# A change to a kernel

A Trainium2 kernel in raw Bass. Each change is traced through the code before it is run; then its result is given, and at the end why.

## The kernel

This version passes the check below. Parts that the changes do not touch are left out, as marked.

~~~python
from contextlib import ExitStack
import concourse.bass as bass
from concourse import mybir
F32 = mybir.dt.float32
F32R = mybir.dt.float32r
I32 = mybir.dt.int32
U32 = mybir.dt.uint32
ALU = mybir.AluOpType
ACT = mybir.ActivationFunctionType
AX = mybir.AxisListType
P = 128
BANK = 512
EPS = 1e-5
class Steps:
    def __init__(self, sem, names):
        self.sem, self.names = sem, names
    def at(self, run, name):
        return self.sem, run * len(self.names) + self.names.index(name) + 1
# ... lines 19 to 28 left out
def build(nc, x, ctx, lnm_g, lnm_b, lnl_g, lnl_b, Wq, Wkv, Wout, rw, rb, w1, w2, cq, ckv, cc, Wr, Wg, Wu, Wd, out):
    B, S, D = x.shape
    M = ctx.shape[1]
# ... lines 32 to 34 left out
    E = rw.shape[1]
    F_B = w2.shape[1]
    F_D = Wd.shape[1]
    HC = 16
    DC = D // HC
    TPB = S // P
    NT = B * TPB
# ... lines 42 to 44 left out
    N = B * S
    ROW = D + 2
    TILES_B = (N - E) // P + E
    TILES_D = (2 * N - E) // P + E
    KNOWN = [(B - 1, B), (2, 3, B)]
    FIRST = [(0, *(-(-((w + 1) * k * S - E * (P - 1)) // P) - w for k in KNOWN[w][:-1])) for w in range(2)]
    EARLY = [FIRST[0][1], FIRST[1][1]]
# ... lines 52 to 57 stand in the diff
    with ExitStack() as stack:
        def sb(name, *shape, dt=F32):
            return stack.enter_context(nc.sbuf_tensor(name, [P, *shape], dt))
        def sem(name):
            return stack.enter_context(nc.semaphore(name))
        X = sb("X", NT, D)
        NRM = sb("NRM", TPB, ROW)
        WC = sb("WC", 4, D)
# ... lines 66 to 72 left out
        IDENT = sb("IDENT", P)
# ... lines 74 to 96 left out
        PSUMS = sb("PSUMS", 2, 2, S)
# ... lines 98 to 104 left out
        RW = sb("RW", 2, E)
        RB = sb("RB", E)
        RBT = RB[:, :].unsqueeze(1).broadcast_to([P, TPB, E])
# ... lines 108 to 121 stand in the diff
        ROW_OF = sb("ROW_OF", TILES_D, dt=I32)
        DONE = sb("DONE", E)
# ... lines 124 to 131 stand in the diff
            def sb1(name, *shape):
                return first.enter_context(nc.sbuf_tensor(name, [P, *shape], F32R))
            WH = sb1("WH", 3, INNER)
# ... lines 135 to 139 left out
            KH = sb1("KH", 2, S)
            KL = sb1("KL", 2, S)
# ... lines 142 to 148 stand in the diff
        TAB8 = sb("TAB8", E, E)
        LINROW = sb("LINROW", 2, TILES_D)
        WS = sb("WS", 2, 2, BANK)
        YS = sb("YS", 8, P)
        CMASK = sb("CMASK", HC)
        CMASK4 = sb("CMASK4", 4)
        CTREP = PT[:, 0, 2, :].rearrange("p (b c k) -> p b c k", b=B, c=4)
        C_BUFS = PTC[:, :, :, :].rearrange("p a b n -> p (a b n)")
        KBD = C_BUFS[:, 0:B * P].rearrange("p (b h k) -> p b h k", b=B, h=4)
        TOPC = C_BUFS[:, BANK:2 * BANK].rearrange("p (t c n) -> p t c n", t=TPB, c=4)
        TOPROWC = C_BUFS[:, 2 * BANK:3 * BANK]
        MINUSC = C_BUFS[:, 3 * BANK:3 * BANK + P]
        VBD = C_BUFS[:, 3 * BANK + P:3 * BANK + P + B * 32].rearrange("p (b n) -> p b n", b=B)
        SUMBD = C_BUFS[:, 3 * BANK + P + B * 32:3 * BANK + P + (B + 1) * 32]
        PSUM = stack.enter_context(nc.psum_tensor("PSUM", [P, 8, BANK], F32))
# ... lines 164 to 166 left out
        INTS = [PSUMS[:, 0, i, 0:E * NT].bitcast(I32) for i in range(2)]
        TOKEN_INTS = PSUMS[:, 0, 0, E * NT:E * NT + NT].bitcast(I32)
        NORMS = [BIG[:, 2, i * TPB * ROW:(i + 1) * TPB * ROW] for i in range(2 * B - 1)]
        NORM = [NORMS[b].rearrange("p (t n) -> p t n", t=TPB) for b in range(B)]
        NORM2 = [NORMS[B + b].rearrange("p (t n) -> p t n", t=TPB) for b in range(B - 1)] + [NRM[:, :, :]]
        FEAT = [OT[:, b, :] for b in range(B)]
        QT = [NORMS[b][:, 0:S] for b in range(B)]
        OC = PSUMS[:, :, 0, :]
# ... lines 175 to 181 stand in the diff
        ld_ctx, ld_g, ld_wq, ld_wk, ld_wv, ld_wout, ld_r, ld_c = (
            sem(f"ld_{n}") for n in ("ctx", "g", "wq", "wk", "wv", "wout", "r", "c"))
        s_gt, s_gk = sem("gains_turned"), sem("gains_kept")
        ld_w1, ld_w2, ld_d1, ld_d2 = (sem(f"ld_{n}") for n in ("w1", "w2", "d1", "d2"))
        cleared = [sem("cleared_b"), sem("cleared_d")]
        s_sent = [[sem(f"rows_{w}{i}") for i in "01"] for w in "bd"]
        s_x = [sem(f"list_tile_{i}") for i in range(8)]
# ... lines 189 to 196 stand in the diff
        runs = ["ctx", ("a", 0)]
        for b in range(B):
            runs += [("a", b + 1)] * (b + 1 < B) + [("r0", b - 1)] * (b > 0)
        runs += [("r0", B - 1)]
        RUN_OF = {name: i for i, name in enumerate(runs)}
        LN = Steps(sem("ln"), ["stats", "aggr"])
        LNP = Steps(sem("ln_pool"), ["eps", "less", "rstd", "bias"])
        s_nrm = sem("normed")
        LNB = [Steps(sem(f"ln_{b}"), ["stats", "aggr"]) for b in range(B)]
        LNBP = [Steps(sem(f"ln_pool_{b}"), ["eps", "less", "rstd", "bias"]) for b in range(B)]
# ... lines 207 to 211 left out
        TURN_OF = {name: i + 1 for i, name in enumerate(turns)}
        s_tr = sem("lane_turned")
        CTD = Steps(sem("ctx_dve"), ["ct", "low", "raw"])
        s_cth = sem("ctx_high")
        XTD = Steps(sem("features_dve"), ["feat", "low"])
# ... lines 217 to 236 left out
        RD0 = Steps(sem("route_b_dve"), R0)
        RP0 = Steps(sem("route_b_pe"), ["logits", "count"])
        s_re0 = sem("route_b_exp")
        RD1 = [Steps(sem(f"route_d_dve{b}"), R1) for b in range(B)]
        RP1 = [Steps(sem(f"route_d_pe{b}"), ["turn", "logits", "count"]) for b in range(B)]
        RA1 = [Steps(sem(f"route_d_act{b}"), ["xf", "exp"]) for b in range(B)]
        s_copied = sem("row_copies")
        TABLES = Steps(sem("tables"), ["has", "used", "mul", "shift", "incl", "incl2", "passed", "moved", "row", "row_of",
                                       "exp", "w_of"])
# ... lines 246 to 253 stand in the diff
        CMASKS = Steps(sem("masks"), ["one", "from", "head", "topc", "minus0", "minus1", "minus2", "minus3", "minus4"])
        CD = Steps(sem("kv_dve"), ["wk", "ctrep", "krep", "vrep", "mask4"])
        CP = Steps(sem("kv_pe"), ["k", "v"])
        s_kb, s_vb = sem("kb"), sem("vb")
        s_taken = [sem("taken_b"), sem("taken_d")]
        CPP = [Steps(sem(f"c_pe{b}"), ["turn", "q", "top", "topturn", "scores", "sums", "pv", "made"]) for b in range(B)]
        CPA = [Steps(sem(f"c_act{b}"), ["feat", "q", "toprow", "exp0", "exp1"]) for b in range(B)]
        CPD = [Steps(sem(f"c_dve{b}"), ["top0", "top1", "rec", "normed"]) for b in range(B)]
        s_cadd = sem("c_added")
        TAKES_BANKS = {"values", "context_values", "qk", "top", "max_turn", "scores", "context_scores", "context_sums", "spread", "out", "a_turn", "r0_turn", "r0_logits", "r0_run"}
        ITERATION = (
            "E A B PC CA0 C CA1 O0 ADD CS V qk p0 p1 t0 s0 t1 p2 t2 D s1 t3 p3 t4 P0 P2 s2 s3 rows mt O1 OUT "
# ... lines 266 to 269 left out
        for g in range(2 * B):
            put(GROUP * g + GROUP - 1, "CS", "context_scores", g)
            for half in range(2 if g < 2 * B - 1 else 0):
                put(GROUP * (g + 1) + 1, "PC", "context_sums", (g, half))
                put(GROUP * (g + 1) + 1, f"CA{half}", "context_add", (g, half))
# ... lines 275 to 325 left out
        last = 2 * B - 1
        for at in ITERATION:
# ... lines 328 to 374 left out
        def stage(which):
            FF, tiles = (F_B, TILES_B) if which == 0 else (F_D, TILES_D)
            return FF, tiles, 0 if which == 0 else TILES_B
# ... lines 378 to 384 left out
        def tile_banks(which, j):
            if which == 0:
                return (3 if j == 1 else 7, (2, 0)[j % 2], (6, 5)[j % 2]) if j < EARLY[0] else (6 + j % 2, (2, 0)[j % 2], 4 + j % 2)
            return (6, 5)[j % 2] if j < 4 else (7, 5)[j % 2], j % 3, (6, 4)[j % 2]
        def fetched(g):
            return s_x[g % 8], 16 * (g // 8 + 1)
        def scattered(g):
            return s_y[g % 8], 16 * (g // 8 + 1)
        def sync_program(sp):
# ... lines 394 to 396 left out
            for i, v in enumerate((lnl_g, lnl_b, lnm_g, lnm_b)):
# ... lines 398 to 403 left out
            sp.dma_start(RW[:, 0, :], rw).then_inc(ld_r, 16)
            sp.dma_start(RW[:, 1, :], Wr).then_inc(ld_r, 16)
# ... lines 406 to 412 stand in the diff
                    sp.dma_start(view[:, a:z, :], EMPTY[:, :].unsqueeze(1).broadcast_to([P, z - a, ROW])).then_inc(cleared[which], 16)
            sp.wait_ge(*CTD.at(0, "raw"))
            sp.wait_ge(s_vctx, 1)
# ... lines 416 to 421 stand in the diff
            sp.wait_ge(s_vp, B * KT)
            for c in range(F_B // P):
# ... lines 424 to 432 left out
            for which in range(2):
                FF, n_tiles, before = stage(which)
                for j in range(n_tiles):
                    if j in FIRST[which]:
                        sp.wait_ge(*table_made(which, j, "row_of"))
# ... lines 438 to 447 stand in the diff
                sp.wait_ge(s_vb, B + 1)
                if which == 1:
                    sp.wait_ge(*CPP[B - 1].at(0, "pv"))
                for k in range(which + 1):
                    for b in range(B):
                        sp.dma_start(PT[:, 2 * k, b, :].rearrange("p (t n) -> p t n", t=TPB),
                                     RES[which][k * N + b * S:k * N + (b + 1) * S, :].rearrange("(p t) n -> p t n", p=P)
                                     ).then_inc(s_back[k][b], 16)
                if which == 0:
                    sp.wait_ge(s_dn, TILES_B)
                    for i, w in enumerate((Wg, Wu)):
# ... lines 459 to 467 left out
        def pool_program(pool):
            pool.memset(IDENT[:, :], 0.0).then_inc(CONST.sem, 1)
            pool.wait_ge(*CONST.at(0, "ident0"))
            pool.affine_select(out=IDENT[:, :], in_=IDENT[:, :], compare_op=ALU.not_equal, fill=1.0, base=0,
                               pattern=[[-1, P]], channel_multiplier=1).then_inc(CONST.sem, 1)
# ... lines 473 to 480 stand in the diff
                pool.memset(MINUS_F, 0.0).then_inc(CONST.sem, 1)
                pool.memset(ROWS_F[:, :, :], 1.0).then_inc(CONST.sem, 1)
                pool.memset(SPREAD_F, 0.0).then_inc(CONST.sem, 1)
                for k in range(2):
                    pool.wait_ge(*CONST.at(0, f"minus{k}"))
                    pool.affine_select(out=MINUS_F, in_=MINUS_F, compare_op=ALU.not_equal, fill=-1.0, base=-64 * k,
                                       pattern=[[0, P]], channel_multiplier=1).then_inc(CONST.sem, 1)
                pool.wait_ge(*CONST.at(0, "rows0"))
                pool.memset(ROWS_F[:, 0:GROUP, 0:GROUP], 0.0).then_inc(CONST.sem, 1)
                pool.wait_ge(*CONST.at(0, "rows1"))
# ... lines 491 to 494 left out
                pool.wait_ge(*CONST.at(0, "rows_c0"))
                pool.affine_select(out=ROWS_F[:, GROUP, 0:GROUP], in_=ROWS_F[:, GROUP, 0:GROUP], compare_op=ALU.is_ge, fill=0.0,
                                   base=0, pattern=[[-M, GROUP]], channel_multiplier=1).then_inc(CONST.sem, 1)
# ... lines 498 to 504 stand in the diff
                    pool.wait_ge(*CONST.at(0, f"spread{k}"))
                    for p in range(GROUP):
                        for half in range(2):
                            part = SPREAD_F[:, p, 64 * half:64 * half + 64]
                            last = pool.affine_select(out=part, in_=part, compare_op=ALU.not_equal, fill=1.0,
                                                      base=-(64 * k + 32 * half + p), pattern=[[0, 64]], channel_multiplier=1)
                    last.then_inc(CONST.sem, 1)
                for i in range(E):
                    last = pool.memset(TIE[:, :, i:i + 1], float(E - i))
                last.then_inc(CONST.sem, 1)
                pool.wait_ge(*CONST.at(0, "ones"))
                pool.affine_select(out=LOWER[:, :], in_=ONES[:, :], compare_op=ALU.is_gt, fill=0.0, base=0, pattern=[[1, P]],
                                   channel_multiplier=-1).then_inc(CONST.sem, 1)
                pool.memset(INCL[:, :, :], 1.0).then_inc(CONST.sem, 1)
                pool.wait_ge(*CONST.at(0, "incl0"))
                pool.affine_select(out=INCL[:, :, :], in_=INCL[:, :, :], compare_op=ALU.is_ge, fill=0.0, base=0,
                                   pattern=[[1, E], [-1, E]], channel_multiplier=0).then_inc(CONST.sem, 1)
                for which in range(2):
                    for i in range(E):
                        last = pool.memset(RUN[:, which, 0, i:i + 1], float(i * N))
                last.then_inc(CONST.sem, 1)
                pool.memset(NEXT[:, E - 1:E], float(N)).then_inc(CONST.sem, 1)
            def scale_and_bias(lane, made, normed, run, j, n, twice=False):
# ... lines 528 to 530 left out
                if twice:
                    pool.tensor_scalar(RSTD[:, j, 0:n], MV[:, j, 0:n, 1], 1.0 + EPS, EPS * EPS, ALU.mult, ALU.add).then_inc(made.sem, 1)
                else:
                    pool.tensor_scalar(RSTD[:, j, 0:n], MV[:, j, 0:n, 1], EPS, None, ALU.add).then_inc(made.sem, 1)
                pool.tensor_scalar(NMR[:, j, 0:n], MV[:, j, 0:n, 0], -1.0, None, ALU.mult).then_inc(made.sem, 1)
# ... lines 536 to 538 left out
                pool.tensor_tensor(NMR[:, j, 0:n], NMR[:, j, 0:n], RSTD[:, j, 0:n], ALU.mult).then_inc(made.sem, 1)
            def send(which, b, rows, parts):
                for k, t in parts:
                    pool.indirect_dma_start(
                        LIST[which], bass.IndirectOffsetOnAxis(ap=SLOT[:, b % 2, k, t:t + 1].bitcast(U32), axis=0),
# ... lines 544 to 553 stand in the diff
            constants()
            for name, a, place, banks in order_a:
                if name == "a_rstd":
                    scale_and_bias(LN, LNP, s_nrm, RUN_OF["a", a], 0, TPB, twice=True)
# ... lines 558 to 564 stand in the diff
                    i, kt = a
                    pool.wait_ge(s_exp, SCORED[name, a])
                    if i == 0:
# ... lines 568 to 572 left out
                    pool.tensor_tensor(PSUMS[:, i % 2], PTT[:, i % 2, 0] if kt == 1 else PSUMS[:, i % 2], PTT[:, i % 2, kt],
                                       ALU.add).then_inc(s_ps, 1)
                elif name == "masks":
                    pool.wait_ge(s_sc, len(scored))
                    pool.memset(CMASK[:, :], 1.0).then_inc(CMASKS.sem, 1)
                    pool.wait_ge(*CMASKS.at(0, "one"))
                    pool.affine_select(out=CMASK[:, :], in_=CMASK[:, :], compare_op=ALU.is_ge, fill=0.0, base=0,
                                       pattern=[[-DC, HC]], channel_multiplier=1).then_inc(CMASKS.sem, 1)
                    pool.wait_ge(*CMASKS.at(0, "from"))
                    pool.affine_select(out=CMASK[:, :], in_=CMASK[:, :], compare_op=ALU.is_ge, fill=0.0, base=DC - 1,
                                       pattern=[[DC, HC]], channel_multiplier=-1).then_inc(CMASKS.sem, 1)
# ... lines 584 to 587 left out
                    for c in range(4):
                        pool.wait_ge(*CMASKS.at(0, f"minus{c}"))
                        pool.affine_select(out=MINUSC.rearrange("p (h k) -> p h k", h=4), in_=MINUSC.rearrange("p (h k) -> p h k", h=4),
                                           compare_op=ALU.not_equal, fill=-1.0, base=-32 * c, pattern=[[-1, 4], [0, M]],
                                           channel_multiplier=1).then_inc(CMASKS.sem, 1)
                    pool.tensor_copy(SUMBD.rearrange("p (h d) -> p h d", h=4),
                                     ROWS_F[:, GROUP, 0:4].unsqueeze(2).broadcast_to([P, 4, DC])).then_inc(s_vb, 1)
                elif name == "kv_spread":
                    pool.wait_ge(*CD.at(0, "mask4"))
                    for b in range(B):
                        pool.tensor_tensor(KBD[:, b, :, :], CMASK4[:, :].unsqueeze(2).broadcast_to([P, 4, M]),
                                           KREP[:, b * M:(b + 1) * M].unsqueeze(1).broadcast_to([P, 4, M]), ALU.mult).then_inc(s_kb, 1)
                        pool.tensor_tensor(VBD[:, b, :].rearrange("p (h d) -> p h d", h=4),
                                           ROWS_F[:, GROUP, 0:4].unsqueeze(2).broadcast_to([P, 4, DC]),
                                           VREP[:, b, :].unsqueeze(1).broadcast_to([P, 4, DC]), ALU.mult).then_inc(s_vb, 1)
                elif name == "ev":
                    scatter(0, a)
            for j in range(EARLY[0], TILES_B):
                scatter(0, j)
            for name, a in order_c:
                if name == "c_scale":
                    scale_and_bias(LNB[a], LNBP[a], s_nrmb[a], 0, a, TPB)
# ... lines 610 to 616 stand in the diff
                elif name == "r_back":
                    send(1, a, [NORM[a], NORM2[a]], [(1, t) for t in range(TPB)])
            for j in range(TILES_D):
                scatter(1, j)
        def scalar_program(act):
# ... lines 622 to 628 left out
            def nrm(t):
                return NRM[:, t, 0:D]
            normalise(RUN_OF["ctx"], 1, lambda t: CTX, lambda t: CTXN, 1)
            def round_weights(w, ld):
                act.wait_ge(ld, 16)
                act.activation(WH[:, w, :], WA[:, w * INNER:(w + 1) * INNER], ACT.Copy).then_inc(s_wh, 1)
            def round_context_keys(part):
                act.wait_ge(s_kc, part + 1)
                act.activation(KCH[:, part * GROUP:(part + 1) * GROUP, :].rearrange("p n m -> p (n m)"), PSUM[:, 7 - part, :],
                               ACT.Copy).then_inc(s_kch, 1)
            def keep_weights(which, j):
                FF, n_tiles, before = stage(which)
                g = before + j
                if j in FIRST[which]:
                    act.wait_ge(*table_made(which, j, "w_of"))
                if j == 0:
                    act.wait_ge(*((ld_w1, 48) if which == 0 else (ld_d1, 32)))
# ... lines 646 to 659 stand in the diff
                if which == 0:
                    keep_weights(which, first)
                    keep_weights(which, first + 1)
                for j in range(first, n_tiles):
                    silu(which, j)
                    if j + 2 < n_tiles:
# ... lines 666 to 668 left out
            act.activation(CTH[:, :], CT, ACT.Copy).then_inc(s_cth, 1)
            round_weights(0, ld_wq)
            normalise(RUN_OF["a", 0], 0, x_of(0), nrm, TPB)
            def split_features(b):
# ... lines 673 to 677 left out
                act.activation(XTH[:, k, :], XT[:, :], ACT.Copy).then_inc(s_xth, 1)
# ... lines 679 to 681 left out
            act.wait_ge(*CONST.at(0, "minus2"))
            act.activation(MINUS[:, :], MINUS_F, ACT.Copy).then_inc(s_const_r, 1)
            for name, a, place, banks in order_a:
                if name == "values":
# ... lines 686 to 689 left out
                    act.activation(V[:, b % 2, kt, :].rearrange("p (a n) -> p a n", a=2), PSUM[:, place:place + 2, :],
                                   ACT.Copy).then_inc(s_v, 1)
                elif name == "context_values":
                    act.wait_ge(s_vctx, 1)
                    act.activation(VC[:, :, :, :].rearrange("p (a b) g n -> p a (b g n)", a=2), PSUM[:, place:place + 2, :],
                                   ACT.Copy).then_inc(s_vc, 1)
                elif name == "context_keys":
                    round_context_keys(a)
                elif name == "spread_rounded":
                    act.wait_ge(*CONST.at(0, "spread"))
                    act.activation(SPREAD[:, :, :], SPREAD_F, ACT.Copy).then_inc(s_const_r, 1)
                elif name == "qk":
# ... lines 702 to 704 left out
                    act.activation(QH[:, a % 2, :], PSUM[:, place, :], ACT.Copy).then_inc(s_qkh, 1)
                    act.activation(KH[:, a % 2, :], PSUM[:, place + 1, :], ACT.Copy).then_inc(s_qkh, 1)
                    if a >= GROUP:
                        act.wait_ge(s_sc, context_of(a // GROUP - 1))
                    act.activation(QF[:, a % GROUP, :], PSUM[:, place, :], ACT.Copy).then_inc(s_qkh, 1)
                elif name == "max_turn":
# ... lines 711 to 713 left out
                    act.activation(TOPROW[:, a % GROUP, :], PSUM[:, place, :], ACT.Copy).then_inc(s_toprow, 1)
# ... lines 715 to 731 left out
                elif name == "pv" and a[1] == KT - 1:
# ... lines 733 to 736 left out
                    act.activation(OT[:, i % OTS, :], PSUM[:, 6, :], ACT.Copy).then_inc(s_ot, 1)
                elif name == "one_over" and a[1] == 0:
# ... lines 739 to 742 left out
                    act.activation(REC[0:64, :], PSUM[0:64, 7, :], ACT.Copy).then_inc(s_half, 1)
                elif name == "one_over" and a[1] == 3:
# ... lines 745 to 748 left out
                    act.activation(RECS[0:64, :], REC[0:64, :], ACT.Copy).then_inc(s_rech, 1)
# ... lines 750 to 769 left out
            for name, a in order_c:
                if name == "c_norm":
                    normalise(0, a, x_of(a), lambda t: NORM[a][:, t, 0:D], TPB, LNBP[a], s_nrmb[a])
                elif name == "c_feat":
                    act.wait_ge(*CPP[a].at(0, "turn"))
                    act.activation(FEAT[a], PSUM[:, 6, :], ACT.Copy).then_inc(CPA[a].sem, 1)
                elif name == "c_q":
                    act.wait_ge(*CPP[a].at(0, "q"))
                    act.activation(QT[a], PSUM[:, 6, :], ACT.Copy).then_inc(CPA[a].sem, 1)
                elif name == "c_topturn":
# ... lines 780 to 782 left out
                    act.activation(TOPROWC, PSUM[:, 6, :], ACT.Copy).then_inc(CPA[a].sem, 1)
# ... lines 784 to 790 left out
                elif name == "r_norm":
                    normalise(1, a, x_of(a), lambda t: NORM[a][:, t, 0:D], TPB, LNBP[a], s_nrmb[a])
                elif name == "r_turn":
                    act.wait_ge(*RP1[a].at(0, "turn"))
# ... lines 795 to 803 stand in the diff
                elif name == "ew":
                    keep_weights(1, a)
# ... lines 806 to 808 left out
        def vector_program(dve):
            def x_of(b):
                return lambda t: X[:, b * TPB + t, :]
            def features(b, bank):
# ... lines 813 to 819 left out
                dve.tensor_scalar(XT[:, :], PSUM[:, bank, :], GAINS[:, 0:1], GAINS[:, 1:2], ALU.mult, ALU.add).then_inc(XTD.sem, 1)
# ... lines 821 to 850 left out
            dve.tensor_scalar(CT, PSUM[:, 7, 0:P], GAINS[:, 2:3], GAINS[:, 3:4], ALU.mult, ALU.add).then_inc(CTD.sem, 1)
# ... lines 852 to 862 left out
            def first_largest(steps, run, names, vals, top, hot, tmp, tmp2, part):
# ... lines 864 to 867 left out
                else:
                    dve.wait_ge(*steps.at(run, names[1]))
                    dve.wait_ge(*CONST.at(0, "tie"))
                    dve.tensor_tensor(tmp, tmp, TIE[:, :, :], ALU.mult).then_inc(steps.sem, 1)
# ... lines 872 to 875 left out
            def route(which, step, b, steps, run, rows, bank):
# ... lines 877 to 882 left out
                def tell(i):
                    i.then_inc(steps.sem, 1)
# ... lines 885 to 906 left out
                elif step == "run":
# ... lines 908 to 910 left out
                    else:
# ... lines 912 to 914 left out
                        dve.wait_ge(s_copied, b + 1)
# ... lines 916 to 920 left out
                    for t in range(TPB):
# ... lines 922 to 926 left out
                        tell(dve.tensor_tensor(RUN[:, which, at + 1, :], RUN[:, which, at, :],
                                               PSUM[:, bank, (TPB + t) * E:(TPB + t + 1) * E], ALU.add))
                    after("run3")
                    tell(dve.tensor_tensor(place, RUN[:, which, b * TPB:(b + 1) * TPB, :], by_tile, ALU.add))
                elif step == "slot":
# ... lines 932 to 935 left out
                    tell(dve.tensor_tensor(share, ROUT[:, b % 2, 2:2 + n], place.unsqueeze(1).broadcast_to([P, n, TPB, E]), ALU.mult))
                    after("share")
                    tell(dve.tensor_reduce(place_f, share, AX.X, ALU.add))
                    after("slotf")
                    tell(dve.tensor_copy(SLOT[:, b % 2, 0:n, :], place_f))
                    if which == 0:
                        dve.wait_ge(s_re0, b + 1)
                        tell(dve.tensor_reduce(sm, ex, AX.X, ALU.add))
# ... lines 944 to 952 stand in the diff
                dve.wait_ge(*made)
                if before:
                    dve.wait_ge(*before)
                dve.tensor_tensor(xb, xb, PSUM[:, bank, :].rearrange("p (t n) -> p t n", t=TPB), ALU.add).then_inc(added, 1)
            def tables(which, level, part):
# ... lines 958 to 960 left out
                end = FIRST[which][level + 1] if early else stage(which)[1]
# ... lines 962 to 969 left out
                def tell(i):
                    i.then_inc(steps.sem, 1)
                if part == "used":
                    dve.wait_ge(s_lin, 1)
                    dve.wait_ge(*CONST.at(0, "incl"))
                    if level:
                        dve.wait_ge(*table_made(which, FIRST[which][level - 1], "base"))
# ... lines 977 to 979 left out
                    else:
                        dve.wait_ge(s_dn, TILES_B)
# ... lines 982 to 1008 left out
                elif part == "moved":
                    after("passed")
                    tell(dve.tensor_tensor(sh, pa, shift.unsqueeze(1).broadcast_to([1, n, E]), ALU.mult))
                    after("moved")
                    tell(dve.tensor_reduce(r, sh, AX.X, ALU.add))
                elif part == "rows":
                    after("row")
                    tell(dve.tensor_tensor(ROW_OF[0:1, first:first + n], r, LINB[0:1, 0:n] if level else LIN[0:1, 0:n], ALU.add))
                    tell(dve.tensor_reduce(c, pa, AX.X, ALU.add))
                elif part == "columns":
                    after("exp")
                    tell(dve.tensor_scalar(W_OF[0:1, first:first + n], c, float(E - 1), float(BANK), ALU.min, ALU.mult))
                else:
                    after("incl2")
                    if level:
                        tell(dve.scalar_tensor_tensor(out=DONE[0:1, :], in0=incl, scalar=float(n * P), in1=DONE[0:1, :],
                                                      op0=ALU.min, op1=ALU.add))
                    else:
                        tell(dve.tensor_scalar(DONE[0:1, :], incl, float(n * P), None, ALU.min))
                    after("done")
                    dve.wait_ge(*CONST.at(0, "next"))
                    tell(dve.scalar_tensor_tensor(out=NEXT[0:1, 0:E - 1], in0=DONE[0:1, 1:E], scalar=float(N), in1=DONE[0:1, 0:E - 1],
# ... lines 1031 to 1058 stand in the diff
                up = PSUM[:, bank + 1, :] if FF == BANK else PSUM[:, bank, FF:2 * FF]
                sl = SIL[:, (before + j) % 3, 0:FF]
                dve.wait_ge(s_sil, before + j + 1)
                dve.tensor_tensor(sl, sl, up, ALU.mult).then_inc(s_hid, 1)
            def scaled(which, j):
                g = stage(which)[2] + j
# ... lines 1065 to 1071 stand in the diff
                if which == 0:
                    keep_x(which, first)
                    keep_x(which, first + 1)
                for j in range(first, n_tiles + LAG[which]):
                    if which == 1 and j - first < len(TABLE_PARTS):
                        tables(which, 2, TABLE_PARTS[j - first])
                    if j < n_tiles:
                        gated(which, j)
                    if j + 2 < n_tiles:
                        keep_x(which, j + 2)
                    if which == 1 or j >= first + LAG[which]:
                        scaled(which, j - LAG[which])
            for name, a, place, banks in order_a:
# ... lines 1085 to 1092 stand in the diff
                    dve.wait_ge(*CONST.at(0, "iota1"))
                    dve.tensor_copy(LIN[:, :], INTS[1][:, :]).then_inc(s_lin, 1)
                elif name == "qk":
# ... lines 1096 to 1111 left out
                elif name == "max_turn":
# ... lines 1113 to 1115 left out
                    else:
                        dve.wait_ge(*CONST.at(0, "topt"))
                    dve.tensor_reduce(TOPT[:, 0:P].rearrange("p (h n) -> p n h", h=2)[:, 0:16 * TPB:16, :],
                                      TOPS[:, :, :, :].rearrange("p t a h -> p t h a"), AX.X, ALU.max).then_inc(s_comb, 1)
                elif name == "one_over":
                    g, c = a
                    cols = slice(c * P, (c + 1) * P)
                    if c == 0:
                        dve.wait_ge(s_half, g + 1)
                        dve.tensor_tensor(REC[0:64, :], REC[0:64, :], PSUM[64:128, 7, :], ALU.add).then_inc(s_sums, 1)
# ... lines 1126 to 1133 left out
                elif name == "spread":
# ... lines 1135 to 1137 left out
                    dve.tensor_tensor(ot, ot, PSUM[:, place:place + 2, :], ALU.mult).then_inc(s_on, 1)
                elif name == "context_add":
                    g, half = a
                    pair = GROUP * g + 2 * half
                    dve.wait_ge(s_bc, 4 * g + half + 1)
                    dve.wait_ge(s_ot, pair + 2)
                    ot = OT[:, pair % OTS:pair % OTS + 2, :]
                    dve.tensor_tensor(ot, ot, PSUM[:, sums_at[a]:sums_at[a] + 2, :], ALU.add).then_inc(s_on, 1)
                elif name == "add":
# ... lines 1147 to 1164 left out
                elif name[0:3] == "r0_" and name not in ("r0_rstd", "r0_out"):
                    route(0, name[3:], a, RD0, a, [NRM], place)
# ... lines 1167 to 1174 stand in the diff
                    keep_x(0, a)
                elif name == "es":
# ... lines 1177 to 1179 left out
                elif name == "kv_copies":
                    dve.wait_ge(ld_c, 48)
                    dve.tensor_copy(WKREP.rearrange("p (h d) -> p h d", h=HC),
                                    WC[:, 2, 0:DC].unsqueeze(1).broadcast_to([P, HC, DC])).then_inc(CD.sem, 1)
# ... lines 1184 to 1186 left out
                    dve.tensor_copy(CTREP[:, :, :, :], CTRAW[:, :].rearrange("p (b k) -> p b k", b=B).unsqueeze(2).broadcast_to(
                        [P, B, 4, M])).then_inc(CD.sem, 1)
                elif name == "kv_kept":
# ... lines 1190 to 1193 left out
                    dve.tensor_reduce(CMASK4[:, :], CMASK[:, :].rearrange("p (c h) -> p h c", c=4), AX.X, ALU.add).then_inc(CD.sem, 1)
            experts(0, EARLY[0])
            def take_back(which, k, b):
# ... lines 1197 to 1202 left out
                dve.tensor_tensor(xb, xb, PT[:, 2 * k, b, :].rearrange("p (t n) -> p t n", t=TPB), ALU.add).then_inc(s_taken[which], 1)
            for name, a in order_c:
# ... lines 1205 to 1218 left out
                elif name == "c_pv":
# ... lines 1220 to 1227 left out
                    dve.tensor_tensor(OC[:, a % 2, :], PSUM[:, 4, :], REC[:, :], ALU.mult).then_inc(CPD[a].sem, 1)
# ... lines 1229 to 1233 left out
                elif name == "r_logits":
                    route(1, "logits", a, RD1[a], 0, [NORM[a], NORM2[a]], 7)
                    route(1, "top", a, RD1[a], 0, [NORM[a], NORM2[a]], 7)
                elif name in ("r_hot", "r_rest", "r_slot"):
                    route(1, name[2:], a, RD1[a], 0, [NORM[a], NORM2[a]], 7)
                elif name == "r_run":
                    route(1, "run", a, RD1[a], 0, [NORM[a], NORM2[a]], 7)
# ... lines 1241 to 1248 stand in the diff
                    gated(1, a)
            experts(1, BEGUN)
# ... lines 1251 to 1253 left out
        def tensor_program(pe):
            free = {i: None for i in range(8)}
            def claim(*banks):
                for bank in banks:
                    if free[bank]:
                        pe.wait_ge(*free[bank])
            def release(banks, by):
                for bank in banks:
                    free[bank] = by
            def turned(bank, src, n, done):
                claim(bank)
                for t in range(n):
                    last = pe.transpose(PSUM[:, bank, t * P:(t + 1) * P], src(t), IDENT[:, :])
# ... lines 1267 to 1271 left out
            def keep_busy(bank, n):
                claim(bank)
                for _ in range(n):
# ... lines 1275 to 1281 stand in the diff
                pe.wait_ge(*fetched(g))
                claim(bank)
# ... lines 1284 to 1290 stand in the diff
                g = before + j
                bank = tile_banks(which, j)[1]
                both = (bank, bank + 1) if FF == BANK else (bank,)
                pe.wait_ge(s_xt, g + 1)
                claim(*both)
                pe.wait_ge(s_ws, g + 1)
                for f in range(2 * FF // P):
                    n, c = divmod(f * P, BANK)
                    last = pe.matmul(PSUM[:, bank + n, c:c + P], WS[:, g % 2, n, c:c + P], XGT[:, g % 3, :], start=True, stop=True)
                if j + 1 < n_tiles and j + 1 not in FIRST[which]:
# ... lines 1301 to 1303 left out
            def down(which, j):
                FF, n_tiles, before = stage(which)
                g, NF = before + j, FF // P
                bank = tile_banks(which, j)[2]
# ... lines 1308 to 1311 left out
                claim(bank)
# ... lines 1313 to 1315 left out
                last.then_inc(s_dn, 1)
                free[bank] = s_ysc, g + 1
            def experts(which, first):
                n_tiles = stage(which)[1]
# ... lines 1320 to 1329 left out
            pe.wait_ge(*CONST.at(0, "ident"))
            pe.wait_ge(ld_g, 64)
            pe.transpose(PSUM[:, 4, 0:4], GROWS, IDENT[0:4, 0:4]).then_inc(s_gt, 1)
# ... lines 1333 to 1355 left out
            for name, a, place, banks in order_a:
# ... lines 1357 to 1439 left out
                elif name == "context_scores":
                    b, half = divmod(a, 2)
                    ctx_b = slice(b * M, (b + 1) * M)
                    pe.wait_ge(s_qkh, 3 * GROUP * (a + 1))
                    if b == 0:
                        pe.wait_ge(s_kcf, half + 1)
# ... lines 1446 to 1472 left out
                elif name == "context_sums":
                    g, half = a
# ... lines 1475 to 1487 left out
                elif name == "rows":
# ... lines 1489 to 1492 left out
                    for k in range(2):
                        for h in range(2):
                            row = 64 * k + 32 * h
# ... lines 1496 to 1502 left out
                    if a == ALL - 1:
                        pe.wait_ge(s_exp, scores_of(a))
                        for kt in range(2, KT):
                            for h in range(2):
                                row = 64 + 32 * h
# ... lines 1508 to 1572 left out
            for name, a in order_c:
                if name == "c_feat":
                    pe.wait_ge(s_nrmb[a], 1)
                    turned(6, lambda t: NORM[a][:, t, 0:D], TPB, CPP[a].sem)
# ... lines 1577 to 1631 left out
                elif name == "r_turn":
                    pe.wait_ge(s_nrmb[a], 2)
                    turned(7, lambda t: NORM[a][:, t, 0:D], TPB, RP1[a].sem)
# ... lines 1635 to 1689 left out
~~~

## The check

Each version is built for the chip and then run in the instruction-level simulator with its race detector on. The run must end, and the outputs must be finite and agree with the reference within bounds. A version can fail by a data race, a semaphore race, a deadlock, NaN or inf, wrong values, a read of memory that it has not written, or a refusal by the build. The simulator fills memory that was never written with NaN and refuses most reads of bytes that still belong to an earlier tile.

## Change 1, to the kernel above

~~~diff
--- before.py
+++ after.py
@@ -52,6 +52,7 @@
     BEGUN = 2
     LAG = (1, 2)
     GROUP = 4
+    RING = 12
     OTS = GROUP + 2
     ALL = B * PAIRS
     assert D == P and B * M == P and S == BANK and HC * M == BANK
@@ -108,14 +109,14 @@
         TIE = sb("TIE", TPB, E)
         ROUT = sb("ROUT", 2, 6, TPB, E)
         RSM = sb("RSM", 2, 8, TPB)
-        FILL = sb("FILL", TPB)
         PLACE = sb("PLACE", 2, 3, TPB, E)
         SLOT = sb("SLOT", 2, 2, TPB, dt=I32)
         RUN = sb("RUN", 2, NT + 1, E)
         LOWER = sb("LOWER", P)
-        JP = sb("JP", TILES_D)
         TOKEN = sb("TOKEN", 2 * NT)
         EMPTY = sb("EMPTY", ROW)
+        LIST_ROWS = [E * N + TILES_B * P, E * N + TILES_D * P]
+        NUMBERS = [sb(f"NUMBERS_{w}", LIST_ROWS[i] // P, dt=I32)[:, :] for i, w in enumerate("bd")]
         LIN = sb("LIN", E * NT)
         INCL = sb("INCL", E, E)
         TAB = sb("TAB", 4, E)
@@ -124,8 +125,6 @@
         NEXT = sb("NEXT", E)
         LINB = sb("LINB", TILES_D)
         W_OF = sb("W_OF", TILES_D, dt=I32)
-        IDX = sb("IDX", 8, dt=I32)
-        DUMP = sb("DUMP", TILES_D)
         KREP = PT[:, 1, 0, 0:P]
         VREP = sb("VREP", B, DC)
         with ExitStack() as first:
@@ -142,7 +141,7 @@
         W2ALL = sb("W2ALL", E * F_B)
         SIL = sb("SIL", 3, BANK)
         XGT = sb("XGT", 3, P)
-        XG = sb("XG", 8, ROW)
+        XG = sb("XG", RING, ROW)
         PASSED = sb("PASSED", TILES_D, E)
         SHIFT = sb("SHIFT", TILES_D, E)
         HAS = sb("HAS", E, NT)
@@ -175,7 +174,7 @@
         def dram(name, rows, width):
             return nc.dram_tensor(name, [rows, width], F32, kind="Internal").ap()
         LIST = [dram("lists_b", E * N + TILES_B * P, ROW), dram("lists_d", E * N + TILES_D * P, ROW)]
-        RES = [dram("results_b", N + TILES_B * P, D), dram("results_d", 2 * N + TILES_D * P, D)]
+        RES = [dram("results_b", N + LIST_ROWS[0], D), dram("results_d", 2 * N + LIST_ROWS[1], D)]
         x_v = x.rearrange("b (p t) d -> p b t d", p=P)
         out_v = out.rearrange("b (p t) d -> p b t d", p=P)
         ld_x = [sem(f"ld_x{b}") for b in range(B)]
@@ -189,8 +188,8 @@
         s_y = [sem(f"result_rows_{i}") for i in range(8)]
         s_back = [[sem(f"back_b{b}") for b in range(B)], [sem(f"back_d{b}") for b in range(B)]]
         s_stored = sem("stored")
-        CONST = Steps(sem("consts"), ["ident0", "ident", "half", "ones", "empty0", "empty", "topt", "minus0", "rows0", "spread0",
-                                      "minus1", "minus2", "rows1", "rows", "rows_c0", "rows_c1", "rows_c", "iota0", "iota2", "iota1",
+        CONST = Steps(sem("consts"), ["ident0", "ident", "half", "ones", "empty", "numbers", "topt", "minus0", "rows0", "spread0",
+                                      "minus1", "minus2", "rows1", "rows", "rows_c0", "rows_c1", "rows_c", "iota2", "iota1",
                                       "spread1", "spread", "tie", "lower", "incl0", "incl", "run", "next"])
         s_lin = sem("lin")
         s_jp = sem("jp")
@@ -246,8 +245,7 @@
         EARLY_TABLES = Steps(sem("early_tables"), ["has", "used", "mul", "shift", "incl", "incl2", "passed", "moved", "row",
                                                    "row_of", "exp", "w_of", "done", "next", "base"])
         MID_TABLES = Steps(sem("mid_tables"), EARLY_TABLES.names)
-        s_dump = sem("dump_rows")
-        s_tx, s_xt, s_fill, s_idx = sem("list_turned"), sem("list_kept"), sem("fill"), sem("row_index")
+        s_tx, s_xt = sem("list_turned"), sem("list_kept")
         s_ws = sem("expert_weights_kept")
         s_gu, s_sil, s_hid = sem("gate_up"), sem("silu"), sem("hidden")
         s_dn, s_ysc = sem("down"), sem("scaled")
@@ -406,7 +404,7 @@
             sp.dma_start(RB[:, :], rb.rearrange("(a e) -> a e", a=1).broadcast_to([P, E])).then_inc(ld_r, 16)
             sp.wait_ge(*CONST.at(0, "empty"))
             for which in range(2):
-                view = LIST[which].rearrange("(p n) w -> p n w", p=P)
+                view = LIST[which].rearrange("(n p) w -> p n w", p=P)
                 n = LIST[which].shape[0] // P
                 for i in range(4):
                     a, z = i * n // 4, (i + 1) * n // 4
@@ -416,6 +414,12 @@
             sp.dma_start(WC[:, 0, :], cq).then_inc(ld_c, 16)
             sp.dma_start(WC[:, 1, :], cc).then_inc(ld_c, 16)
             sp.dma_start(WC[:, 2, 0:2 * DC], ckv).then_inc(ld_c, 16)
+            sp.wait_ge(*CONST.at(0, "numbers"))
+            for which in range(2):
+                view = LIST[which].rearrange("(n p) w -> p n w", p=P)
+                sp.wait_ge(cleared[which], 64)
+                with nc.allow_non_contiguous_dma(reason="one number of each row"):
+                    sp.dma_start(view[:, :, D:D + 1], NUMBERS[which].bitcast(F32).unsqueeze(2)).then_inc(cleared[which], 16)
             sp.wait_ge(s_pv, (B - 1) * PAIRS)
             sp.dma_start(W1U.rearrange("p (e n) -> p e n", e=E), w1[:, :, F_B:].rearrange("e p n -> p e n")).then_inc(ld_w1, 16)
             sp.wait_ge(s_qk, ALL)
@@ -438,10 +442,12 @@
                         known = KNOWN[which][FIRST[which].index(j)]
                         for b in (known - 2, known - 1):
                             sp.wait_ge(*rows_done(which, b))
+                    if before + j >= RING:
+                        sp.wait_ge(*scattered(before + j - RING))
                     if before + j >= 8:
-                        sp.wait_ge(s_ysc, before + j - 7)
-                    at = sp.value_load(ROW_OF[0:1, j:j + 1], min_val=0, max_val=E * N + (n_tiles - 1) * P)
-                    sp.dma_start(XG[:, (before + j) % 8, :], LIST[which][bass.ds(at, P), :]).then_inc(s_x[(before + j) % 8], 16)
+                        sp.wait_ge(*fetched(before + j - 8))
+                    at = sp.value_load(ROW_OF[0:1, j:j + 1])
+                    sp.dma_start(XG[:, (before + j) % RING, :], LIST[which][bass.ds(at, P), :]).then_inc(s_x[(before + j) % 8], 16)
                 for g in range(before + n_tiles - 8, before + n_tiles):
                     sp.wait_ge(*scattered(g))
                 sp.wait_ge(s_kb, B)
@@ -473,8 +479,9 @@
             pool.memset(MINUS_HALF[:, :], -0.5).then_inc(CONST.sem, 1)
             pool.memset(ONES[:, :], 1.0).then_inc(CONST.sem, 1)
             pool.memset(EMPTY[:, :], 0.0).then_inc(CONST.sem, 1)
-            pool.wait_ge(*CONST.at(0, "empty0"))
-            pool.memset(EMPTY[:, D:D + 1], -1.0).then_inc(CONST.sem, 1)
+            for which in range(2):
+                last = pool.iota(NUMBERS[which], [[P, LIST_ROWS[which] // P]], base=(which + 1) * N, channel_multiplier=1)
+            last.then_inc(CONST.sem, 1)
             pool.wait_ge(*CONST.at(0, "half"))
             def constants():
                 pool.memset(TOPT[:, :], 0.0).then_inc(CONST.sem, 1)
@@ -498,7 +505,6 @@
                 pool.wait_ge(*CONST.at(0, "rows_c1"))
                 pool.affine_select(out=ROWS_F[:, GROUP, 0:GROUP], in_=ROWS_F[:, GROUP, 0:GROUP], compare_op=ALU.is_ge, fill=0.0,
                                    base=M - 1, pattern=[[M, GROUP]], channel_multiplier=-1).then_inc(CONST.sem, 1)
-                pool.iota(INTS[0][:, 0:TILES_D], [[P, TILES_D]], base=0, channel_multiplier=1).then_inc(CONST.sem, 1)
                 pool.iota(TOKEN_INTS, [[S, B], [1, TPB]], base=0, channel_multiplier=TPB).then_inc(CONST.sem, 1)
                 pool.iota(INTS[1][:, :], [[P, E * NT]], base=0, channel_multiplier=0).then_inc(CONST.sem, 1)
                 for k in range(2):
@@ -544,10 +550,9 @@
                         rows[k][:, t, :], None).then_inc(s_sent[which][b % 2], 16)
             def scatter(which, j):
                 g = stage(which)[2] + j
-                pool.wait_ge(s_idx, g + 1)
                 pool.wait_ge(s_ysc, g + 1)
                 pool.indirect_dma_start(
-                    RES[which], bass.IndirectOffsetOnAxis(ap=IDX[:, g % 8:g % 8 + 1].bitcast(U32), axis=0),
+                    RES[which], bass.IndirectOffsetOnAxis(ap=XG[:, g % RING, D:D + 1].bitcast(U32), axis=0),
                     YS[:, g % 8, :], None).then_inc(s_y[g % 8], 16)
             scale_and_bias(LN, LNP, s_nrm, RUN_OF["ctx"], 1, 1)
             scale_and_bias(LN, LNP, s_nrm, RUN_OF["a", 0], 0, TPB, twice=True)
@@ -558,7 +563,7 @@
                 elif name == "r0_rstd":
                     scale_and_bias(LN, LNP, s_nrm, RUN_OF["r0", a], 0, TPB)
                 elif name == "r0_send":
-                    pool.wait_ge(cleared[0], 64)
+                    pool.wait_ge(cleared[0], 80)
                     pool.wait_ge(*RD0.at(a, "wt0"))
                     send(0, a, [NRM], [(0, t) for t in range(TPB)])
                 elif name == "scores" and a[1] in ((1, 2, 3) if a[0] < ALL - 1 else (1,)):
@@ -610,7 +615,7 @@
                 elif name == "r_scale":
                     scale_and_bias(LNB[a], LNBP[a], s_nrmb[a], 1, a, TPB)
                 elif name == "r_front":
-                    pool.wait_ge(cleared[1], 64)
+                    pool.wait_ge(cleared[1], 80)
                     pool.wait_ge(s_copied, a + 1)
                     pool.wait_ge(*RD1[a].at(0, "slot"))
                     send(1, a, [NORM[a], NORM2[a]], [(0, t) for t in range(TPB)])
@@ -646,14 +651,12 @@
                 if g >= 2:
                     act.wait_ge(s_gu, g - 1)
                 n = 2 * FF // BANK
-                at = act.value_load(W_OF[0:1, j:j + 1], min_val=0, max_val=(E - 1) * BANK)
+                at = act.value_load(W_OF[0:1, j:j + 1])
                 act.activation(WS[:, g % 2, 0:n, :], BIG[:, 0:n, bass.ds(at, BANK)], ACT.Copy).then_inc(s_ws, 1)
             def silu(which, j):
                 FF, n_tiles, before = stage(which)
                 g = before + j
                 act.wait_ge(s_gu, g + 1)
-                if g >= 3:
-                    act.wait_ge(s_dn, g - 2)
                 act.activation(SIL[:, g % 3, 0:FF], PSUM[:, tile_banks(which, j)[1], 0:FF], ACT.Silu).then_inc(s_sil, 1)
             def experts(which, first):
                 n_tiles = stage(which)[1]
@@ -795,9 +798,9 @@
                     act.activation(FEAT[a], PSUM[:, 7, :], ACT.Copy).then_inc(RA1[a].sem, 1)
                     act.wait_ge(s_nrmb[a], 2)
                     act.activation(NORM2[a][:, :, 0:D], NORM[a][:, :, 0:D], ACT.Copy)
-                    act.wait_ge(s_jp, 2)
-                    act.activation(NORM[a][:, :, D], TOKEN[:, a * TPB:(a + 1) * TPB], ACT.Copy)
-                    act.activation(NORM2[a][:, :, D], TOKEN[:, NT + a * TPB:NT + (a + 1) * TPB], ACT.Copy).then_inc(s_copied, 1)
+                    act.wait_ge(s_jp, 1)
+                    act.activation(NORM[a][:, :, D].bitcast(I32), TOKEN[:, a * TPB:(a + 1) * TPB], ACT.Copy)
+                    act.activation(NORM2[a][:, :, D].bitcast(I32), TOKEN[:, NT + a * TPB:NT + (a + 1) * TPB], ACT.Copy).then_inc(s_copied, 1)
                 elif name == "r_rest":
                     act.wait_ge(*RD1[a].at(0, "diff"))
                     act.activation(RSM[:, a % 2, 3], RSM[:, a % 2, 2], ACT.Exp).then_inc(RA1[a].sem, 1)
@@ -944,9 +947,9 @@
                         after("sum")
                         tell(dve.reciprocal(rc, sm))
                 else:
-                    dve.wait_ge(s_jp, 2)
+                    dve.wait_ge(s_jp, 1)
                     after("rc")
-                    tell(dve.tensor_scalar(rows[0][:, :, D], TOKEN[:, b * TPB:(b + 1) * TPB], 0.0, None, ALU.add))
+                    tell(dve.tensor_scalar(rows[0][:, :, D].bitcast(I32), TOKEN[:, b * TPB:(b + 1) * TPB], 0.0, None, ALU.add))
                     tell(dve.tensor_copy(rows[0][:, :, D + 1], rc))
             def add_to_x(b, bank, made, added, before):
                 xb = X[:, b * TPB:(b + 1) * TPB, :]
@@ -1031,28 +1034,12 @@
                                                   op0=ALU.add, op1=ALU.subtract))
                     tell(dve.tensor_scalar(LINB[0:1, 0:stage(which)[1] - end], LIN[0:1, 0:stage(which)[1] - end], DONE[0:1, 0:1], None, ALU.add))
             TABLE_PARTS = ("used", "shift", "passed", "moved", "rows", "columns")
-            def dump_rows(which):
-                FF, n_tiles, before = stage(which)
-                if which == 1:
-                    dve.wait_ge(s_idx, TILES_B)
-                dve.tensor_scalar(DUMP[:, 0:n_tiles], JP[:, 0:n_tiles], float((which + 1) * N + 1), None, ALU.add).then_inc(s_dump, 1)
             def keep_x(which, j):
                 g = stage(which)[2] + j
-                r = g % 8
                 dve.wait_ge(s_tx, g + 1)
                 if g >= 3:
                     dve.wait_ge(s_gu, g - 2)
                 dve.tensor_copy(XGT[:, g % 3, :], PSUM[:, tile_banks(which, j)[0], 0:P]).then_inc(s_xt, 1)
-                o = FILL[:, g % TPB:g % TPB + 1]
-                dve.wait_ge(*fetched(g))
-                dve.wait_ge(s_dump, which + 1)
-                if g >= TPB:
-                    dve.wait_ge(s_idx, g - TPB + 1)
-                dve.tensor_scalar(o, XG[:, r, D:D + 1], 0.0, DUMP[:, j:j + 1], ALU.is_lt, ALU.mult).then_inc(s_fill, 1)
-                dve.wait_ge(s_fill, g + 1)
-                if g >= 8:
-                    dve.wait_ge(*scattered(g - 8))
-                dve.tensor_tensor(IDX[:, r:r + 1], o, XG[:, r, D:D + 1], ALU.add).then_inc(s_idx, 1)
             def gated(which, j):
                 FF, n_tiles, before = stage(which)
                 bank = tile_banks(which, j)[1]
@@ -1065,7 +1052,7 @@
                 dve.wait_ge(s_dn, g + 1)
                 if g >= 8:
                     dve.wait_ge(*scattered(g - 8))
-                dve.tensor_scalar(YS[:, g % 8, :], PSUM[:, tile_banks(which, j)[2], 0:D], XG[:, g % 8, D + 1:D + 2], None,
+                dve.tensor_scalar(YS[:, g % 8, :], PSUM[:, tile_banks(which, j)[2], 0:D], XG[:, g % RING, D + 1:D + 2], None,
                                   ALU.mult).then_inc(s_ysc, 1)
             def experts(which, first):
                 n_tiles = stage(which)[1]
@@ -1085,8 +1072,6 @@
                 if name == "context_kept":
                     keep_context_keys(a)
                 elif name == "counters":
-                    dve.wait_ge(*CONST.at(0, "iota0"))
-                    dve.tensor_copy(JP[:, :], INTS[0][:, 0:TILES_D]).then_inc(s_jp, 1)
                     dve.wait_ge(*CONST.at(0, "iota2"))
                     dve.tensor_scalar(TOKEN[:, NT:2 * NT], TOKEN_INTS, float(N), None, ALU.add)
                     dve.tensor_copy(TOKEN[:, 0:NT], TOKEN_INTS).then_inc(s_jp, 1)
@@ -1167,8 +1152,6 @@
                 elif name == "e_tables":
                     for part in (TABLE_PARTS[0:4], (), ("columns",), ("done",))[a]:
                         tables(0, 0, part)
-                    if a == 2:
-                        dump_rows(0)
                 elif name == "table":
                     tables(0, 1, TABLE_PARTS[a])
                 elif name == "ek":
@@ -1241,8 +1224,6 @@
                 elif name == "e_tables":
                     for part in TABLE_PARTS + ("done",):
                         tables(1, a, part)
-                    if a == 0:
-                        dump_rows(1)
                 elif name == "ek":
                     keep_x(1, a)
                 elif name == "eh":
@@ -1275,7 +1256,7 @@
                     pe.matmul(PSUM[:, bank, :], MINUS[:, :], SPREAD[:, :, :], start=True, stop=True)
             column = [{}, {}]
             def read_column(which, j):
-                column[which][j] = pe.value_load(W_OF[0:1, j:j + 1], min_val=0, max_val=(E - 1) * BANK)
+                column[which][j] = pe.value_load(W_OF[0:1, j:j + 1])
             def turn_x(which, j):
                 g = stage(which)[2] + j
                 bank = tile_banks(which, j)[0]
@@ -1284,7 +1265,7 @@
                 if j in FIRST[which]:
                     pe.wait_ge(*table_made(which, j, "w_of"))
                     read_column(which, j)
-                pe.transpose(PSUM[:, bank, 0:P], XG[:, g % 8, 0:D], IDENT[:, :]).then_inc(s_tx, 1)
+                pe.transpose(PSUM[:, bank, 0:P], XG[:, g % RING, 0:D], IDENT[:, :]).then_inc(s_tx, 1)
                 free[bank] = s_xt, g + 1
             def gate_up(which, j):
                 FF, n_tiles, before = stage(which)
~~~

### Trace

1. Hunks in order.
- `RING = 12`.
- `FILL`, `JP`, `IDX`, `DUMP` go; `LIST_ROWS` and two I32 tiles `NUMBERS` come.
- `XG` gets 12 slots.
- `RES` grows to `(which+1)*N + LIST_ROWS`.
- `CONST` names: `empty0`, `iota0` go, `numbers` comes. `s_dump`, `s_fill`, `s_idx` go.
- Clearing view becomes `(n p)`; one number DMA per list adds 16 to `cleared`.
- Fetch: waits `scattered(g-12)` and `fetched(g-8)`, slot `% RING`, `value_load` without bounds.
- Pool: `EMPTY` all zero, two iotas, one iota removed; scatter index comes from `XG[.., D]`; `cleared` waits are 80.
- ACT: `value_load` unbounded; `silu` loses its `s_dn` wait; `s_jp` wait 1; tokens written as I32.
- DVE: tokens as I32, `dump_rows` and the index part of `keep_x` removed, `scaled` reads the ring, the `JP` copy removed.
- PE: unbounded load, `turn_x` on the ring.

2. Sizes. `B * M == P`, `HC * M == BANK`, HC=16 give M=32, B=4; S=512, so N=2048 and NT=16. E is not printed as a number; take 8. TILES_B = 2040//128+8 = 23, TILES_D = 4088//128+8 = 39. `LIST_ROWS` = 16384+2944 = 19328 and 16384+4992 = 21376, both multiples of 128 (151 and 167 columns). In general N and TILES*P are multiples of P, so the division is exact.

3. Space. `NUMBERS` adds 1272 bytes per partition, `XG` adds 4*130*4 = 2080, the removed tiles give back about 360. Net about 3 KB. The total cannot be formed, since many allocations are left out.

4. `CONST` count. Pool increments in order: ident0, ident, half, ones, empty (5), numbers (6, only on the second iota), then topt, minus0, rows0, spread0, and later rows_c, iota2, iota1. The name list has the same order. Does "numbers" cover the first iota? Each Pool core takes its share of instruction N before N+1, and completion needs all eight cores, so the second iota's increment implies the first has finished. Closed.

5. Numbers. Iota gives `(which+1)*N + P*i + p` at partition p, column i. View `(n p)` puts row i*P+p there, so list row r holds `(which+1)*N + r`. The maximum for which=1 is 4096+21375, and `RES[1]` has 4096+21376 rows: in range by one. The first list: 2048+19327 against 2048+19328 rows. Good.

6. Number DMA. It writes 4 bytes per row over rows cleared by four DMAs. `sp.wait_ge(cleared[which], 64)` stands before it, the full count of those four, so the write-after-write is ordered. The Trainium skill's DMA page says that only the full completion count shows the data has landed; 64 and then 80 are full counts. Descriptors: 128*167/16 = 1336 per engine, far below 65,535. `send(0..)` and `send(1..)` wait for 80, so a token row lands after its number.

7. Does SP reach that DMA in time? It stands after `CTD raw` and `s_vctx`, while Pool needs 80 only at `r0_send`. Batch 0's rows to send need its attention with the context values, hence the product behind `s_vctx`. The "numbers" iotas precede `constants()`. No cycle is visible.

8. Tokens as integers. `rows[0][:, :, D].bitcast(I32)` receives TOKEN+0.0, at most 4095, exact in fp32 and converted on output. ACT does the same with Copy into `NORM` and `NORM2`. Would anything treat the bits as floats afterwards? Printed uses of these rows are 0:D (transposes and ACT's copy into `NORM2`), D+1 (`scaled`) and DMA. The bits are small subnormals, not NaN, and DMA of F32 to F32 does not cast. `s_jp` now has one increment, on the second TOKEN write; both waits ask for 1. The DVE computes the other half first on the same queue, so the increment stands behind both.

9. Uniqueness of scatter indices. Filler rows carry their own list row number, so they collide only if two tiles fetch the same list row. Is that possible for unused tiles? The old bound was `E * N + (n_tiles - 1) * P`, and `r` adds a shift per passed expert to `LIN = j*P`; consecutive unused tiles therefore advance by 128 rows past E*N. Used tiles stay inside an expert's N rows, because N is a multiple of 128. The shift arithmetic is partly left out but unchanged. The old weight for filler rows is 0 in both versions, and `RES` reads cover only the first `(which+1)*N` rows.

10. Ring reuse. Trips: g=0..7 wait for nothing new; g=8 waits `fetched(0)` = (s_x[0],16); g=12 goes to slot 0 after `scattered(0)` = (s_y[0],16) and `fetched(4)`; g=23 goes to slot 11 after `scattered(11)` = (s_y[3],32) and `fetched(15)`; last g=61 goes to slot 1 after `scattered(49)` and `fetched(53)`. Readers of slot 0 for tile 0: PE transpose, DVE `scaled`, Pool's index. The scatter waits `s_ysc >= g+1`, DVE's `scaled` waits `s_dn >= g+1`, and PE's `down` follows `turn_x`. So `scattered(g-12)` covers all three.

11. Semaphore sharing. Could `s_x[0] >= 16` be met by a mix of fetches 0 and 8? Fetch 8 is issued only after `fetched(0)`, so no. Could `s_y[0] >= 16` mix scatters 0 and 8? Scatter 8 waits `s_ysc >= 9`, and `scaled(8)` waits `scattered(0)`. Closed.

12. Lost DVE wait on `fetched(g)`. `scaled` reads `XG[.., D+1]` after `s_dn >= g+1`; PE executed `pe.wait_ge(*fetched(g))` in `turn_x(g)` earlier. Pool reads D after `s_ysc`. Both are ordered transitively.

13. Deadlock by ring. In stage 1 Pool scatters only after `order_c`. The first fetch there needing a stage-1 scatter is j=12. DVE begins 4 tiles in `order_c` and gates 2 of them, so Pool's `order_c` work does not hang on j=12. Stage 0's fetches need only earlier tiles' scatters. Closed.

14. `silu`. ACT writes `SIL[g%3]`; the previous readers are DVE `gated(g-3)` and PE `down(g-3)`. What orders `down(g-3)` now? ACT waits `s_gu >= g+1`, from PE's `gate_up(g)`. The Trainium skill's TensorE page says MATMULs start and complete in program order, so it suffices that `down(g-3)` is issued before `gate_up(g)`. PE's expert loop is left out. DVE shows gated(j), then scaled(j-LAG) with LAG 1 or 2, so `down(j-2)` is wanted between j and j+1; a PE lag of at most 2 closes this. Only a PE order running three tiles ahead would race. `gated(g-3)` precedes `down(g-3)` if that matmul waits for `s_hid`, in a line left out.

15. `value_load` without bounds. Values are within range by unchanged tables (columns clipped by `ALU.min` to E-1). The Trainium skill does not say how the builder treats an unbounded register; nothing printed makes it fail.

16. Removed `INTS[0]` iota and `JP`: no printed reader remains. `keep_x` keeps `s_tx` and the `s_gu` guard for `XGT`.

17. Weighing. No fault follows from the printed lines. The riskiest new access is `SIL[:, g % 3]` without the `s_dn` wait, covered by `act.wait_ge(s_gu, g + 1)` and PE's program order; after it come the unbounded loads and the 3 KB of space. The ring is closed by `sp.wait_ge(*scattered(before + j - RING))`. The forecast is a pass.

Verdict before the run: it passes the check (chance of passing: 80 in 100).

### Result

The version passed the check. It also gave the right result on a Trainium2 chip.

## Why change 1 passed

A near version failed with a semaphore race:

~~~text
SemaphoreRace: Pool (I-1299) increments semaphore 132:result_rows_0 from 16 to 32 and is not ordered after SP (I-194)'s wait for it >= 16, which can be met by Pool (I-1267) (incremented it to 16) and also by this update: on hardware the wait may pass after either.
~~~

From that version to this one:

~~~diff
--- before.py
+++ after.py
@@ -51,5 +51,4 @@
     EARLY = [FIRST[0][1], FIRST[1][1]]
     BEGUN = 2
-    SCALED = 16
     LAG = (1, 2)
     GROUP = 4
@@ -150,5 +149,5 @@
         LINROW = sb("LINROW", 2, TILES_D)
         WS = sb("WS", 2, 2, BANK)
-        YS = sb("YS", SCALED, P)
+        YS = sb("YS", 8, P)
         CMASK = sb("CMASK", HC)
         CMASK4 = sb("CMASK4", 4)
@@ -555,5 +554,5 @@
                 pool.indirect_dma_start(
                     RES[which], bass.IndirectOffsetOnAxis(ap=XG[:, g % RING, D:D + 1].bitcast(U32), axis=0),
-                    YS[:, g % SCALED, :], None).then_inc(s_y[g % 8], 16)
+                    YS[:, g % 8, :], None).then_inc(s_y[g % 8], 16)
             scale_and_bias(LN, LNP, s_nrm, RUN_OF["ctx"], 1, 1)
             scale_and_bias(LN, LNP, s_nrm, RUN_OF["a", 0], 0, TPB, twice=True)
@@ -800,5 +799,5 @@
                     act.wait_ge(s_nrmb[a], 2)
                     act.activation(NORM2[a][:, :, 0:D], NORM[a][:, :, 0:D], ACT.Copy)
-                    act.wait_ge(s_jp, 2)
+                    act.wait_ge(s_jp, 1)
                     act.activation(NORM[a][:, :, D].bitcast(I32), TOKEN[:, a * TPB:(a + 1) * TPB], ACT.Copy)
                     act.activation(NORM2[a][:, :, D].bitcast(I32), TOKEN[:, NT + a * TPB:NT + (a + 1) * TPB], ACT.Copy).then_inc(s_copied, 1)
@@ -1052,7 +1051,7 @@
                 g = stage(which)[2] + j
                 dve.wait_ge(s_dn, g + 1)
-                if g >= SCALED:
-                    dve.wait_ge(*scattered(g - SCALED))
-                dve.tensor_scalar(YS[:, g % SCALED, :], PSUM[:, tile_banks(which, j)[2], 0:D], XG[:, g % RING, D + 1:D + 2], None,
+                if g >= 8:
+                    dve.wait_ge(*scattered(g - 8))
+                dve.tensor_scalar(YS[:, g % 8, :], PSUM[:, tile_banks(which, j)[2], 0:D], XG[:, g % RING, D + 1:D + 2], None,
                                   ALU.mult).then_inc(s_ysc, 1)
             def experts(which, first):
~~~

The change could most easily have broken at the ring wait on the fetch side: `sp.wait_ge(*scattered(before + j - RING))`. For tile 12 it waits `result_rows_0` for 16. Scatters 0 and 8 both add 16 to that semaphore, since it is chosen by `g % 8`.

What keeps this right is in `scaled`: `if g >= 8: dve.wait_ge(*scattered(g - 8))`. Pool's scatter 8 waits `s_ysc` for 9, and DVE gives that only after it has seen `result_rows_0` at 16. Scatter 0 has then fully landed before scatter 8 starts, so neither increment can satisfy the wait for 16 early.

In the near version `SCALED = 16` sized `YS`, and the DVE wait became `scattered(g - SCALED)`, first made at g=16. Nothing then held scatter 8 behind scatter 0. The message names two Pool increments, to 16 and from 16 to 32, and an SP wait for 16. They are likely scatters 0 and 8 and the tile 12 fetch.

The deciding rule is in the message, and the Trainium skill's DMA page agrees: two DMAs in flight on one semaphore can together fill the count before the first has landed. SP could then overwrite ring slot 0 while scatter 0 still reads its indices there. That outcome on a chip was not run.

The trace in hindsight. The forecast was right. Step 11 decided it: "Scatter 8 waits s_ysc >= 9, and scaled(8) waits scattered(0)", the very chain the near version lost. Step 10 supplied the new SP waits and its trips recount correctly, up to g=61 in slot 1. Step 17 ranked the `SIL` reuse as riskiest and step 11's chain was not weighed there. Step 14 rested on the left-out PE loop, step 7 on an inference about `s_vctx`, step 2 on E=8, and step 15 on the builder's handling of unbounded loads. The pass settles for the checker the `SIL` order, the unbounded loads and the space. The chip run gave the right result once, which does not prove the orders there.

To carry over. When a ring grows past the number of semaphores that count its DMAs, check that the second DMA on each semaphore cannot start until some engine in its chain has waited for the first one's full count. A larger result buffer can remove exactly that wait.
